# A change to a kernel

A Trainium2 kernel in Tile for eight cores. Each change is traced through the code before it is run; then its result is given, and at the end why.

## The reference

~~~python
import numpy as np
import jax
import jax.numpy as jnp
def _softmax(x, axis=-1):
    return jax.nn.softmax(x, axis=axis)
def _gelu(x):
    return jax.nn.gelu(x, approximate=True)
def _silu(x):
    return jax.nn.silu(x)
def _sigmoid(x):
    return jax.nn.sigmoid(x)
def _layernorm(x, axis=-1, eps=1e-05):
    m = jnp.mean(x, axis=axis, keepdims=True)
    v = jnp.var(x, axis=axis, keepdims=True)
    return (x - m) / jnp.sqrt(v + eps)
def _scatter_add(tgt, idx, src, axis=0):
    return tgt.at[idx].add(src)
def _segment_sum(src, seg, n):
    return jax.ops.segment_sum(src, seg, n)
kernel_name = 'mk_adj_resnorm_d1_adj_r2_423bc6'
def setup_float32(seed: int=0):
    np.random.seed(seed)
    _w = jnp.asarray
    def _rec_inputs():
        import jax
        import jax.numpy as jnp
        _gk = jax.random.key(0)
        x = -0.0001538 + 1 * jax.random.normal(jax.random.fold_in(_gk, 1), (16, 512, 384), jnp.float32)
        _a = jax.random.bernoulli(jax.random.fold_in(_gk, 2), 0.0078125, (16, 512, 512))
        _a = jnp.logical_or(_a, jnp.swapaxes(_a, -1, -2))
        _a = jnp.logical_or(_a, jnp.eye(512, dtype=bool))
        _af = _a.astype(jnp.float32)
        _af = _af * jax.random.uniform(jax.random.fold_in(_gk, 3), (16, 512, 512), jnp.float32, 0.05, 5.06092)
        adj = _af
        return (x, adj)
    x, adj = _rec_inputs()
    def _L0_gnn_setup():
        import jax, jax.numpy as jnp
        import numpy as np
        D_MODEL = 384
        NHEADS = 8
        D_FF = 1536
        B, N = (8, 512)
        EPS = 1e-06
        def _rmsnorm(x, alpha, gamma):
            x = x * jax.lax.rsqrt(jnp.mean(x * x, axis=-1, keepdims=True) + EPS)
            return alpha * x + gamma
        key = jax.random.key(0)
        ks = jax.random.split(key, 10)
        d, f = (D_MODEL, D_FF)
        s = 1.0 / np.sqrt(d)
        inp = {'x': jax.random.normal(ks[0], (B, N, d), dtype=jnp.float32), 'attn_bias': jax.random.normal(ks[1], (B, N, N), dtype=jnp.float32), 'wq': jax.random.normal(ks[2], (d, d), dtype=jnp.float32) * s, 'bq': jnp.zeros((d,), jnp.float32), 'wk': jax.random.normal(ks[3], (d, d), dtype=jnp.float32) * s, 'bk': jnp.zeros((d,), jnp.float32), 'wv': jax.random.normal(ks[4], (d, d), dtype=jnp.float32) * s, 'bv': jnp.zeros((d,), jnp.float32), 'wo': jax.random.normal(ks[5], (d, d), dtype=jnp.float32) * s, 'bo': jnp.zeros((d,), jnp.float32), 'w1': jax.random.normal(ks[6], (d, f), dtype=jnp.float32) * s, 'b1': jnp.zeros((f,), jnp.float32), 'w2': jax.random.normal(ks[7], (f, d), dtype=jnp.float32) * (1.0 / np.sqrt(f)), 'b2': jnp.zeros((d,), jnp.float32), 'alpha1': jnp.ones((d,), jnp.float32), 'gamma1': jnp.ones((d,), jnp.float32), 'alpha2': jnp.ones((d,), jnp.float32), 'gamma2': jnp.ones((d,), jnp.float32)}
        return inp
    _L0_gnn_all = _L0_gnn_setup()
    _L0_gnn_in = {k: v for k, v in _L0_gnn_all.items() if k in ('wq', 'bq', 'wk', 'bk', 'wv', 'bv', 'wo', 'bo', 'w1', 'b1', 'w2', 'b2', 'alpha1', 'gamma1', 'alpha2', 'gamma2')}
    del _L0_gnn_all
    return {'x': x, 'adj': adj, 'L0_gnn_wq': _L0_gnn_in['wq'], 'L0_gnn_bq': _L0_gnn_in['bq'], 'L0_gnn_wk': _L0_gnn_in['wk'], 'L0_gnn_bk': _L0_gnn_in['bk'], 'L0_gnn_wv': _L0_gnn_in['wv'], 'L0_gnn_bv': _L0_gnn_in['bv'], 'L0_gnn_wo': _L0_gnn_in['wo'], 'L0_gnn_bo': _L0_gnn_in['bo'], 'L0_gnn_w1': _L0_gnn_in['w1'], 'L0_gnn_b1': _L0_gnn_in['b1'], 'L0_gnn_w2': _L0_gnn_in['w2'], 'L0_gnn_b2': _L0_gnn_in['b2'], 'L0_gnn_alpha1': _L0_gnn_in['alpha1'], 'L0_gnn_gamma1': _L0_gnn_in['gamma1'], 'L0_gnn_alpha2': _L0_gnn_in['alpha2'], 'L0_gnn_gamma2': _L0_gnn_in['gamma2']}
def reference_float32(x, adj, L0_gnn_wq, L0_gnn_bq, L0_gnn_wk, L0_gnn_bk, L0_gnn_wv, L0_gnn_bv, L0_gnn_wo, L0_gnn_bo, L0_gnn_w1, L0_gnn_b1, L0_gnn_w2, L0_gnn_b2, L0_gnn_alpha1, L0_gnn_gamma1, L0_gnn_alpha2, L0_gnn_gamma2):
    import jax
    import jax.numpy as jnp
    def _L0_gnn_ref(x, attn_bias, wq, bq, wk, bk, wv, bv, wo, bo, w1, b1, w2, b2, alpha1, gamma1, alpha2, gamma2):
        import jax, jax.numpy as jnp
        import numpy as np
        D_MODEL = 384
        NHEADS = 8
        D_FF = 1536
        B, N = (8, 512)
        EPS = 1e-06
        def _rmsnorm(x, alpha, gamma):
            x = x * jax.lax.rsqrt(jnp.mean(x * x, axis=-1, keepdims=True) + EPS)
            return alpha * x + gamma
        b, n, d = x.shape
        h = NHEADS
        dh = d // h
        scaling = dh ** (-0.5)
        def split_heads(t):
            return t.reshape(b, n, h, dh).transpose(0, 2, 1, 3)
        q = split_heads(x @ wq + bq)
        k = split_heads(x @ wk + bk)
        v = split_heads(x @ wv + bv)
        scores = jnp.einsum('bhqd,bhkd->bhqk', q, k) * scaling
        scores = scores + attn_bias[:, None, :, :]
        attn = jax.nn.softmax(scores, axis=-1)
        ctx = jnp.einsum('bhij,bhjd->bhid', attn, v)
        ctx = ctx.transpose(0, 2, 1, 3).reshape(b, n, d)
        attn_out = ctx @ wo + bo
        x = _rmsnorm(x + attn_out, alpha1, gamma1)
        ff = jax.nn.silu(x @ w1 + b1) @ w2 + b2
        x = _rmsnorm(x + ff, alpha2, gamma2)
        return x
    x = _layernorm(x + _L0_gnn_ref(x, adj, L0_gnn_wq, L0_gnn_bq, L0_gnn_wk, L0_gnn_bk, L0_gnn_wv, L0_gnn_bv, L0_gnn_wo, L0_gnn_bo, L0_gnn_w1, L0_gnn_b1, L0_gnn_w2, L0_gnn_b2, L0_gnn_alpha1, L0_gnn_gamma1, L0_gnn_alpha2, L0_gnn_gamma2), axis=-1)
    return x
_drawn_inputs = setup_float32
def setup_float32(seed=0):
    import zlib
    import numpy as np
    out = dict(_drawn_inputs(seed))
    spreads = {'L0_gnn_bq': (0.0, 0.8),
     'L0_gnn_bk': (0.0, 0.8),
     'L0_gnn_bv': (0.0, 0.1),
     'L0_gnn_bo': (0.0, 0.1),
     'L0_gnn_b1': (0.0, 0.34),
     'L0_gnn_b2': (0.0, 0.1),
     'L0_gnn_alpha1': (1.0, 0.2),
     'L0_gnn_gamma1': (1.0, 0.2),
     'L0_gnn_alpha2': (1.0, 0.2),
     'L0_gnn_gamma2': (1.0, 0.2)}
    factors = {}
    for name, (base, spread) in spreads.items():
        noise = np.random.default_rng([zlib.crc32(name.encode()), seed]).standard_normal(out[name].shape)
        drawn = base * np.exp(spread * noise) if base else spread * noise
        out[name] = jnp.asarray(drawn.astype(out[name].dtype))
    for name, factor in factors.items():
        out[name] = (out[name] * factor).astype(out[name].dtype)
    return out
def setup_inputs():
    return {k: jnp.asarray(v).astype(jnp.bfloat16) for k, v in setup_float32(0).items()}
def reference(**inputs):
    out = reference_float32(**{k: v.astype(jnp.float32) for k, v in inputs.items()})
    return jax.tree.map(lambda v: v.astype(jnp.bfloat16), out)
~~~

## The kernel

This version passes the check below.

~~~python
from concourse import mybir
from concourse.libnrt import PhysicalAddress, get_dma_mask_from_physical, logical_to_physical_core_id
from concourse.masks import make_identity
AF = mybir.ActivationFunctionType
ALU = mybir.AluOpType
BF = mybir.dt.bfloat16
F32 = mybir.dt.float32
ET = mybir.EngineType
NB = 2
N = 512
D = 384
H = 8
DH = 48
F = 1536
KC = D // 128
FB = F // 128
TB = N // 128
EPS = 1e-6
LN_EPS = 1e-5
SCALE = DH ** -0.5
P = "L0_gnn_"
def input_shard_spec():
    c = ("core_a", "core_b", "hbm")
    return {"x": (c, None, None), "adj": (c, None, None)}
def _phys(logical, node):
    return logical_to_physical_core_id(logical, node, trn_type="TRN2")
class Kernel:
    def __init__(self, tc, ins, out):
        self.tc, self.nc, self.ins, self.out = tc, tc.nc, ins, out
    def mm(self, name):
        return self.ps.tile([128, 512], F32, name=name, tag="mm", bufs=3)
    def mmb(self, name):
        return self.ps.tile([128, 512], BF, name=name, tag="mm", bufs=3)
    def load_inputs(self):
        nc, ins, c = self.nc, self.ins, self.const
        self.x = [c.tile([128, TB, D], BF, name=f"x{b}") for b in range(NB)]
        self.adj = [c.tile([128, TB, N], BF, name=f"adj{b}") for b in range(NB)]
        self.ident = c.tile([128, 128], BF, name="ident")
        warm = c.tile([128, N], BF, name="warm")
        nc.vector.memset(warm[:], 0.0)
        make_identity(nc, self.ident[:])
        q = nc.sync
        def lx(b):
            q.dma_start(out=self.x[b][:], in_=ins["x"][b].rearrange("(j p) d -> p j d", p=128))
        def la(b):
            q.dma_start(out=self.adj[b][:], in_=ins["adj"][b].rearrange("(j p) k -> p j k", p=128))
        def lw(name, kc, n, pool=None, **kw):
            t = (c if pool is None else pool).tile([128, kc, n], BF, name=name, **kw)
            q.dma_start(out=t[:], in_=ins[P + name].rearrange("(c p) n -> p c n", p=128))
            return t
        lx(0)
        wq0 = lw("wq", KC, D, self.act, tag="hT", bufs=2)
        wk0 = lw("wk", KC, D, self.act, tag="hT", bufs=2)
        rows = c.tile([32, 128], BF, name="rows")
        nc.vector.memset(rows[:], 0.0)
        a = nc.scalar
        for i, nm in enumerate(("bq", "bk")):
            a.dma_start(
                out=rows[4 * i:4 * i + 4, :].rearrange("r (s e) -> r s e", s=2)[:, :, 0:DH],
                in_=ins[P + nm].rearrange("(r s e) -> r s e", s=2, e=DH),
            )
        a.dma_start(out=rows[8:20, :], in_=ins[P + "b1"].rearrange("(r e) -> r e", e=128))
        for i, nm in enumerate(("alpha1", "gamma1", "bv")):
            a.dma_start(out=rows[20 + 3 * i:23 + 3 * i, :], in_=ins[P + nm].rearrange("(r e) -> r e", e=128))
        la(0)
        self.wv = lw("wv", KC, D)
        self.wo = lw("wo", KC, D)
        bc = {}
        for nm in ("bo", "gamma2", "alpha1", "gamma1", "b2", "alpha2"):
            bc[nm] = c.tile([128, D], BF, name=nm + "_bc")
        self.bc = bc
        def lbc(*nms):
            for nm in nms:
                q.dma_start(out=bc[nm][:], in_=ins[P + nm][:].partition_broadcast(128))
        lbc("bo")
        lx(1)
        la(1)
        lbc("gamma2", "alpha1", "gamma1", "b2", "alpha2")
        self.w1 = lw("w1", KC, F)
        self.w2 = lw("w2", FB, D)
        wp = self.mm("warm_ps")
        for _ in range(9):
            nc.tensor.matmul(wp[:], lhsT=warm[:, 0:128], rhs=warm[:], start=True, stop=True)
        self.wq = c.tile([128, KC, H, 64], BF, name="wqp")
        self.wk = c.tile([128, KC, H, 64], BF, name="wkp")
        nc.vector.memset(self.wq[:, :, :, DH:64], 0.0)
        nc.vector.memset(self.wk[:, :, :, DH:64], 0.0)
        for src, dst in ((wq0, self.wq), (wk0, self.wk)):
            nc.vector.tensor_copy(dst[:, :, :, 0:DH], src[:].rearrange("p c (h e) -> p c h e", e=DH))
        pr = self.mmb("rows_ps")
        nc.tensor.transpose(pr[:, 0:32], rows[:], self.ident[0:32, 0:32])
        self.cols = c.tile([128, 32], F32, name="cols")
        nc.vector.tensor_copy(self.cols[:], pr[:, 0:32])
        self.bvc = c.tile([128, KC], BF, name="bvc")
        nc.vector.tensor_copy(self.bvc[:], pr[:, 26:29])
        self.nhalf = c.tile([128, TB], F32, name="nhalf")
        nc.vector.memset(self.nhalf[:], -0.5)
    def consts2(self):
        nc, c, bc = self.nc, self.const, self.bc
        cp = self.mm("cb_ps")
        for k in range(KC):
            nc.tensor.matmul(cp[:, 0:D], lhsT=self.bvc[:, k:k + 1].to_broadcast([128, 128]), rhs=self.wo[:, k, :], start=k == 0, stop=k == KC - 1)
        cb = c.tile([128, D], BF, name="cb")
        nc.vector.tensor_add(cb[:], cp[:, 0:D], bc["bo"][:])
        self.g1b2 = c.tile([128, D], BF, name="g1b2")
        self.xr, self.xg = [], []
        for b in range(NB):
            xr = c.tile([128, TB, D], BF, name=f"xr{b}")
            for t in range(TB):
                nc.gpsimd.tensor_add(xr[:, t], self.x[b][:, t], cb[:])
            self.xr.append(xr)
        nc.gpsimd.tensor_add(self.g1b2[:], bc["gamma1"][:], bc["b2"][:])
        for b in range(NB):
            for t in range(TB):
                nc.gpsimd.tensor_add(self.x[b][:, t], self.x[b][:, t], bc["gamma2"][:])
            self.xg.append(self.x[b])
    def qkv(self, b):
        nc = self.nc
        xT = self.act.tile([128, KC, N], BF, name="xT", tag="T", bufs=2)
        for c in range(KC):
            p = self.mmb("xT_ps")
            for j in range(TB):
                nc.tensor.transpose(p[:, j * 128:(j + 1) * 128], self.x[b][:, j, c * 128:(c + 1) * 128], self.ident[:])
            nc.vector.tensor_copy(xT[:, c, :], p[:])
        qT = self.act.tile([128, H // 2, N], BF, name="qT", bufs=2)
        kT = self.act.tile([128, H // 2, N], BF, name="kT", bufs=2)
        expA = self.act.tile([128, TB, N], BF, name="expA", bufs=2)
        va = self.act.tile([128, TB, H, DH + 1], BF, name="va", bufs=2)
        nc.gpsimd.memset(va[:, :, :, DH:DH + 1], 1.0)
        def proj(hp, w, dst, col, eng):
            p = self.mm("qk_ps")
            for c in range(KC):
                nc.tensor.matmul(p[:], lhsT=w[:, c, 2 * hp:2 * hp + 2, :].rearrange("p h e -> p (h e)"), rhs=xT[:, c, :], start=c == 0, stop=c == KC - 1)
            bias = self.cols[:, col + hp:col + hp + 1]
            if eng is nc.scalar:
                nc.scalar.activation(dst[:, hp, :], p[:], AF.Identity, bias=bias)
            else:
                nc.vector.tensor_scalar_add(dst[:, hp, :], p[:], bias)
        def adjt(kb):
            p = self.mmb("adjT_ps")
            for j in range(TB):
                nc.tensor.transpose(p[:, j * 128:(j + 1) * 128], self.adj[b][:, j, kb * 128:(kb + 1) * 128], self.ident[:])
            nc.scalar.activation(expA[:, kb, :], p[:], AF.Exp)
        def v(t):
            p = self.mm("v_ps")
            for c in range(KC):
                nc.tensor.matmul(p[:, 0:D], lhsT=xT[:, c, t * 128:(t + 1) * 128], rhs=self.wv[:, c, :], start=c == 0, stop=c == KC - 1)
            nc.vector.tensor_copy(va[:, t, :, 0:DH], p[:, 0:D].rearrange("p (h e) -> p h e", e=DH))
        for hp in range(H // 2):
            proj(hp, self.wq, qT, 0, nc.vector)
            proj(hp, self.wk, kT, 4, nc.scalar if b == 0 else nc.vector)
            adjt(hp)
            v(hp)
        return qT, kT, expA, va
    def attn(self, b, st, hp, ctx):
        nc = self.nc
        qT, kT, expA, va = st
        Ps = []
        for kb in range(TB):
            s = self.ps.tile([128, 2, 512], F32, name="s", tag="s", bufs=2)
            for hh in range(2):
                r = slice(64 * hh, 64 * hh + DH)
                nc.tensor.matmul(s[:, hh, :], lhsT=kT[r, hp, kb * 128:(kb + 1) * 128], rhs=qT[r, hp, :], start=True, stop=True)
            e = self.act.tile([128, 2, N], BF, name="e", bufs=4)
            nc.scalar.activation(e[:], s[:], AF.Exp, scale=SCALE)
            pt = self.act.tile([128, 2, N], BF, name="pt", bufs=8)
            nc.vector.tensor_mul(pt[:], e[:], expA[:, kb:kb + 1, :].to_broadcast([128, 2, N]))
            Ps.append(pt)
        pv = self.ps.tile([128, 2, TB, DH + 1], F32, name="pv", tag="pv", bufs=1)
        for hh in range(2):
            for t in range(TB):
                for kb in range(TB):
                    nc.tensor.matmul(pv[:, hh, t, :], lhsT=Ps[kb][:, hh, t * 128:(t + 1) * 128], rhs=va[:, kb, 2 * hp + hh, :], start=kb == 0, stop=kb == TB - 1)
        rz = self.sm.tile([128, 2, TB], F32, name="rz", bufs=2)
        nc.vector.reciprocal(rz[:], pv[:, :, :, DH])
        for hh in range(2):
            h = 2 * hp + hh
            nc.vector.tensor_mul(ctx[:, :, h * DH:(h + 1) * DH], pv[:, hh, :, 0:DH], rz[:, hh, :].unsqueeze(2).to_broadcast([128, TB, DH]))
    def rstd(self, ss, n, scale, eps, name):
        nc = self.nc
        v = self.sm.tile([128, TB], F32, name=name + "v", bufs=2)
        o = self.sm.tile([128, TB], F32, name=name + "o", bufs=2)
        nc.vector.tensor_scalar(out=v[:, 0:n], in0=ss, scalar1=scale, scalar2=eps, op0=ALU.mult, op1=ALU.add)
        nc.gpsimd.tensor_tensor(out=o[:, 0:n], in0=v[:, 0:n], in1=self.nhalf[:, 0:n], op=ALU.pow)
        return o
    def phase2a(self, b, ctx):
        nc = self.nc
        ctxT = self.act.tile([128, KC, N], BF, name="ctxT", tag="T", bufs=2)
        for c in range(KC):
            p = self.mmb("ctxT_ps")
            for t in range(TB):
                nc.tensor.transpose(p[:, t * 128:(t + 1) * 128], ctx[:, t, c * 128:(c + 1) * 128], self.ident[:])
            nc.vector.tensor_copy(ctxT[:, c, :], p[:])
        r = self.act.tile([128, TB, D], BF, name="r", bufs=1)
        xh = r
        u = self.act.tile([128, TB, D], BF, name="u", bufs=2)
        ss = self.sm.tile([128, TB], F32, name="ss", bufs=2)
        junk = self.act.tile([128, D], BF, name="junk", tag="junk2", bufs=1)
        for t in range(TB):
            p = self.mm("wo_ps")
            for c in range(KC):
                nc.tensor.matmul(p[:, 0:D], lhsT=ctxT[:, c, t * 128:(t + 1) * 128], rhs=self.wo[:, c, :], start=c == 0, stop=c == KC - 1)
            nc.vector.tensor_add(r[:, t], p[:, 0:D], self.xr[b][:, t])
            nc.scalar.activation(junk[:], r[:, t], AF.Square, accum_out=ss[:, t:t + 1])
        rs = self.rstd(ss[:], TB, 1.0 / D, EPS, "rs1")
        for t in range(TB):
            nc.vector.tensor_scalar_mul(xh[:, t], r[:, t], rs[:, t:t + 1])
        x1T = self.act.tile([128, KC, N], BF, name="x1T", tag="T", bufs=2)
        for c in range(KC):
            p = self.mmb("x1T_ps")
            for t in range(TB):
                nc.tensor.transpose(p[:, t * 128:(t + 1) * 128], xh[:, t, c * 128:(c + 1) * 128], self.ident[:])
            nc.vector.tensor_scalar(out=x1T[:, c, :], in0=p[:], scalar1=self.cols[:, 20 + c:21 + c], scalar2=self.cols[:, 23 + c:24 + c], op0=ALU.mult, op1=ALU.add)
        for t in range(TB):
            nc.gpsimd.tensor_mul(u[:, t], xh[:, t], self.bc["alpha1"][:])
            nc.gpsimd.tensor_add(u[:, t], u[:, t], self.g1b2[:])
        return x1T, u
    def ffn1(self, b, x1T):
        nc = self.nc
        hT = self.act.tile([128, FB, N], BF, name="hT", bufs=2)
        for f in range(FB):
            p = self.mm("f1_ps")
            for c in range(KC):
                nc.tensor.matmul(p[:], lhsT=self.w1[:, c, f * 128:(f + 1) * 128], rhs=x1T[:, c, :], start=c == 0, stop=c == KC - 1)
            nc.scalar.activation(hT[:, f, :], p[:], AF.Silu, bias=self.cols[:, 8 + f:9 + f])
        return hT
    def phase2b(self, b, hT, u, y, ts=range(TB)):
        nc = self.nc
        junk = self.act.tile([128, D], BF, name="junk2", bufs=1)
        for t in ts:
            p = self.mm("f2_ps")
            for f in range(FB):
                nc.tensor.matmul(p[:, 0:D], lhsT=hT[:, f, t * 128:(t + 1) * 128], rhs=self.w2[:, f, :], start=f == 0, stop=f == FB - 1)
            r2 = self.act.tile([128, D], BF, name="r2", bufs=2)
            nc.vector.tensor_add(r2[:], p[:, 0:D], u[:, t])
            ss = self.sm.tile([128, 1], F32, name="ss2", bufs=2)
            nc.scalar.activation(junk[:], r2[:], AF.Square, accum_out=ss[:])
            rs = self.rstd(ss[:], 1, 1.0 / D, EPS, "rs2")
            y0 = self.act.tile([128, D], BF, name="y0", bufs=2)
            nc.vector.scalar_tensor_tensor(out=y0[:], in0=r2[:], scalar=rs[:, 0:1], in1=self.bc["alpha2"][:], op0=ALU.mult, op1=ALU.mult)
            nc.vector.tensor_add(y0[:], y0[:], self.xg[b][:, t])
            st = self.sm.tile([128, 6], F32, name="st", bufs=2)
            mv = self.sm.tile([128, 2], F32, name="mv", bufs=2)
            nc.vector.bn_stats(out=st[:], in_=y0[:])
            nc.vector.bn_aggr(out=mv[:], in_=st[:])
            rs3 = self.rstd(mv[:, 1:2], 1, 1.0, LN_EPS, "rs3")
            nc.vector.tensor_scalar(out=y[:, t], in0=y0[:], scalar1=mv[:, 0:1], scalar2=rs3[:, 0:1], op0=ALU.subtract, op1=ALU.mult)
def kernel(tc, ins, outs):
    nc = tc.nc
    out = outs[0]
    pieces = [(0, 0, TB)] + [(1, t, t + 1) for t in range(TB)]
    with (
        tc.sbuf_pool(name="const", bufs=1) as const,
        tc.sbuf_pool(name="act", bufs=1) as act,
        tc.sbuf_pool(name="sm", bufs=1) as sm,
        tc.psum_pool(name="ps", bufs=1) as ps,
    ):
        k = Kernel(tc, ins, out)
        k.const, k.act, k.sm, k.ps = const, act, sm, ps
        pid = nc.sync.partition_id()
        y = [const.tile([128, e - s, D], BF, name=f"y{i}") for i, (b, s, e) in enumerate(pieces)]
        rx = [const.tile([128, 7, e - s, D], BF, name=f"rx{i}") for i, (b, s, e) in enumerate(pieces)]
        yb = [y[0], None]
        k.load_inputs()
        st0 = k.qkv(0)
        ctx = [act.tile([128, TB, D], BF, name=f"ctx{b}") for b in range(NB)]
        for hp in range(4):
            k.attn(0, st0, hp, ctx[0])
        st1 = k.qkv(1)
        k.consts2()
        for hp in range(4):
            k.attn(1, st1, hp, ctx[1])
        x1T0, u0 = k.phase2a(0, ctx[0])
        h0 = k.ffn1(0, x1T0)
        x1T1, u1 = k.phase2a(1, ctx[1])
        class Y1:
            def __getitem__(self, key):
                return y[1 + key[1]][:, 0]
        with tc.collective(replica_groups=[list(range(8))], shared_outs=[t[:] for t in rx], sems=5) as cc:
            def send(i, first=False):
                for arm in tc.SwitchCoreId([ET.Pool], n=256):
                    r = arm.logical % 8
                    base = arm.logical - r
                    if r == 0:
                        if first:
                            cc.wait_entry_barrier(synchronizes=[t[:] for t in rx])
                        continue
                    dp = _phys(base, arm.node_id_4)
                    pa = PhysicalAddress.from_phys(dp)
                    mask = get_dma_mask_from_physical(arm.pa.phys, dp)
                    cc.remote_dma(rx[i][:, r - 1], y[i][:], remote_sem=cc.sems[i], pid=pa.pnc, routing_id=pa.rid, dma_engine_mask=mask)
            k.phase2b(0, h0, u0, y[0])
            send(0, first=True)
            h1 = k.ffn1(1, x1T1)
            for t in range(TB):
                k.phase2b(1, h1, u1, Y1(), [t])
                send(1 + t)
            for arm in tc.SwitchCoreId([ET.Pool], n=256):
                if arm.logical % 8:
                    continue
                inc = sum(
                    get_dma_mask_from_physical(_phys(arm.logical + s, arm.node_id_4), arm.pa.phys).bit_count()
                    for s in range(1, 8)
                )
                for i in range(len(pieces)):
                    cc.wait_inc(cc.sems[i], inc, acquire=[rx[i][:]])
        for kk in tc.Switch({ET.SP: pid}, n=8):
            if kk:
                continue
            for i, (b, s, e) in enumerate(pieces):
                o = [out[NB * r + b].rearrange("(j p) d -> p j d", p=128)[:, s:e] for r in range(8)]
                nc.sync.dma_start(out=o[0], in_=y[i][:])
                for r in range(1, 8):
                    nc.sync.dma_start(out=o[r], in_=rx[i][:, r - 1])
~~~

## The check

Each version is built for the chip and then run in the instruction-level simulator with its race detector on. The run must end, and the outputs must be finite and agree with the reference within bounds. A version can fail by a data race, a semaphore race, a deadlock, NaN or inf, wrong values, a read of memory that it has not written, or a refusal by the build. The simulator fills memory that was never written with NaN and refuses most reads of bytes that still belong to an earlier tile. Tile gives a tile its slot at its first write; tiles of one tag take their slots in the order in which the code first writes them, while other ready work may be reordered; a deadlock over slots is found when the kernel is built.

## Change 1, to the kernel above

~~~diff
--- before.py
+++ after.py
@@ -1,3 +1,4 @@
+from contextlib import ExitStack
 from concourse import mybir
 from concourse.libnrt import PhysicalAddress, get_dma_mask_from_physical, logical_to_physical_core_id
 from concourse.masks import make_identity
@@ -34,7 +35,7 @@
     def load_inputs(self):
         nc, ins, c = self.nc, self.ins, self.const
         self.x = [c.tile([128, TB, D], BF, name=f"x{b}") for b in range(NB)]
-        self.adj = [c.tile([128, TB, N], BF, name=f"adj{b}") for b in range(NB)]
+        self.adj = [self.att.tile([128, TB, N], BF, name=f"adj{b}") for b in range(NB)]
         self.ident = c.tile([128, 128], BF, name="ident")
         warm = c.tile([128, N], BF, name="warm")
         nc.vector.memset(warm[:], 0.0)
@@ -109,6 +110,8 @@
             for t in range(TB):
                 nc.gpsimd.tensor_add(xr[:, t], self.x[b][:, t], cb[:])
             self.xr.append(xr)
+    def consts3(self):
+        nc, bc = self.nc, self.bc
         nc.gpsimd.tensor_add(self.g1b2[:], bc["gamma1"][:], bc["b2"][:])
         for b in range(NB):
             for t in range(TB):
@@ -122,10 +125,10 @@
             for j in range(TB):
                 nc.tensor.transpose(p[:, j * 128:(j + 1) * 128], self.x[b][:, j, c * 128:(c + 1) * 128], self.ident[:])
             nc.vector.tensor_copy(xT[:, c, :], p[:])
-        qT = self.act.tile([128, H // 2, N], BF, name="qT", bufs=2)
-        kT = self.act.tile([128, H // 2, N], BF, name="kT", bufs=2)
-        expA = self.act.tile([128, TB, N], BF, name="expA", bufs=2)
-        va = self.act.tile([128, TB, H, DH + 1], BF, name="va", bufs=2)
+        qT = self.att.tile([128, H // 2, N], BF, name="qT", bufs=2)
+        kT = self.att.tile([128, H // 2, N], BF, name="kT", bufs=2)
+        expA = self.att.tile([128, TB, N], BF, name="expA", bufs=2)
+        va = self.att.tile([128, TB, H, DH + 1], BF, name="va", bufs=2)
         nc.gpsimd.memset(va[:, :, :, DH:DH + 1], 1.0)
         def proj(hp, w, dst, col, eng):
             p = self.mm("qk_ps")
@@ -161,10 +164,11 @@
             for hh in range(2):
                 r = slice(64 * hh, 64 * hh + DH)
                 nc.tensor.matmul(s[:, hh, :], lhsT=kT[r, hp, kb * 128:(kb + 1) * 128], rhs=qT[r, hp, :], start=True, stop=True)
-            e = self.act.tile([128, 2, N], BF, name="e", bufs=4)
+            e = self.att.tile([128, 2, N], BF, name="e", bufs=6)
             nc.scalar.activation(e[:], s[:], AF.Exp, scale=SCALE)
-            pt = self.act.tile([128, 2, N], BF, name="pt", bufs=8)
-            nc.vector.tensor_mul(pt[:], e[:], expA[:, kb:kb + 1, :].to_broadcast([128, 2, N]))
+            pt = self.att.tile([128, 2, N], BF, name="pt", bufs=10)
+            eng = nc.gpsimd if kb == 1 and hp % 2 == 0 else nc.vector
+            eng.tensor_mul(pt[:], e[:], expA[:, kb:kb + 1, :].to_broadcast([128, 2, N]))
             Ps.append(pt)
         pv = self.ps.tile([128, 2, TB, DH + 1], F32, name="pv", tag="pv", bufs=1)
         for hh in range(2):
@@ -191,9 +195,8 @@
             for t in range(TB):
                 nc.tensor.transpose(p[:, t * 128:(t + 1) * 128], ctx[:, t, c * 128:(c + 1) * 128], self.ident[:])
             nc.vector.tensor_copy(ctxT[:, c, :], p[:])
-        r = self.act.tile([128, TB, D], BF, name="r", bufs=1)
+        r = self.act.tile([128, TB, D], BF, name="r", bufs=2)
         xh = r
-        u = self.act.tile([128, TB, D], BF, name="u", bufs=2)
         ss = self.sm.tile([128, TB], F32, name="ss", bufs=2)
         junk = self.act.tile([128, D], BF, name="junk", tag="junk2", bufs=1)
         for t in range(TB):
@@ -211,10 +214,14 @@
             for t in range(TB):
                 nc.tensor.transpose(p[:, t * 128:(t + 1) * 128], xh[:, t, c * 128:(c + 1) * 128], self.ident[:])
             nc.vector.tensor_scalar(out=x1T[:, c, :], in0=p[:], scalar1=self.cols[:, 20 + c:21 + c], scalar2=self.cols[:, 23 + c:24 + c], op0=ALU.mult, op1=ALU.add)
+        return x1T, xh
+    def resid(self, xh):
+        nc = self.nc
+        u = self.act.tile([128, TB, D], BF, name="u", bufs=2)
         for t in range(TB):
             nc.gpsimd.tensor_mul(u[:, t], xh[:, t], self.bc["alpha1"][:])
             nc.gpsimd.tensor_add(u[:, t], u[:, t], self.g1b2[:])
-        return x1T, u
+        return u
     def ffn1(self, b, x1T):
         nc = self.nc
         hT = self.act.tile([128, FB, N], BF, name="hT", bufs=2)
@@ -254,25 +261,33 @@
         tc.sbuf_pool(name="act", bufs=1) as act,
         tc.sbuf_pool(name="sm", bufs=1) as sm,
         tc.psum_pool(name="ps", bufs=1) as ps,
+        ExitStack() as stack,
     ):
         k = Kernel(tc, ins, out)
         k.const, k.act, k.sm, k.ps = const, act, sm, ps
         pid = nc.sync.partition_id()
         y = [const.tile([128, e - s, D], BF, name=f"y{i}") for i, (b, s, e) in enumerate(pieces)]
-        rx = [const.tile([128, 7, e - s, D], BF, name=f"rx{i}") for i, (b, s, e) in enumerate(pieces)]
-        yb = [y[0], None]
+        attpool = tc.sbuf_pool(name="att", bufs=1)
+        k.att = attpool.__enter__()
         k.load_inputs()
         st0 = k.qkv(0)
         ctx = [act.tile([128, TB, D], BF, name=f"ctx{b}") for b in range(NB)]
+        k.consts2()
         for hp in range(4):
             k.attn(0, st0, hp, ctx[0])
         st1 = k.qkv(1)
-        k.consts2()
-        for hp in range(4):
-            k.attn(1, st1, hp, ctx[1])
-        x1T0, u0 = k.phase2a(0, ctx[0])
+        k.consts3()
+        k.attn(1, st1, 0, ctx[1])
+        k.attn(1, st1, 1, ctx[1])
+        x1T0, xh0 = k.phase2a(0, ctx[0])
+        k.attn(1, st1, 2, ctx[1])
+        k.attn(1, st1, 3, ctx[1])
         h0 = k.ffn1(0, x1T0)
-        x1T1, u1 = k.phase2a(1, ctx[1])
+        x1T1, xh1 = k.phase2a(1, ctx[1])
+        u0 = k.resid(xh0)
+        attpool.__exit__(None, None, None)
+        rxpool = stack.enter_context(tc.sbuf_pool(name="rxp", bufs=1))
+        rx = [rxpool.tile([128, 7, e - s, D], BF, name=f"rx{i}") for i, (b, s, e) in enumerate(pieces)]
         class Y1:
             def __getitem__(self, key):
                 return y[1 + key[1]][:, 0]
@@ -292,6 +307,7 @@
             k.phase2b(0, h0, u0, y[0])
             send(0, first=True)
             h1 = k.ffn1(1, x1T1)
+            u1 = k.resid(xh1)
             for t in range(TB):
                 k.phase2b(1, h1, u1, Y1(), [t])
                 send(1 + t)
~~~

### Trace

1. Hunks in order.
   - `ExitStack` is imported.
   - `adj`, `qT`, `kT`, `expA`, `va`, `e` and `pt` move to a pool `att`; `e` goes from 4 to 6 slots and `pt` from 8 to 10.
   - `consts2` is split; its tail becomes `consts3` (g1b2, and x += gamma2 in place).
   - One `pt` multiply (kb == 1, even hp) goes to `nc.gpsimd`.
   - `r` gets 2 slots. `u` moves to `resid`, and `phase2a` returns `xh`.
   - In `kernel`, `consts2` comes before batch 0's attention, and `phase2a(0)` sits between batch 1's attn 1 and 2.
   - `att` closes before the collective, `rx` is placed in a later pool `rxp`, unused `yb` goes, and `u1` is built after `ffn1(1)`.

2. Names. `consts3` binds `nc, bc` and otherwise uses `self.g1b2`, `self.x` and `self.xg`. `self.g1b2 = c.tile(...)` and `self.xr, self.xg = [], []` stay in `consts2`, which runs first. `k.att` is set before `load_inputs`, its first user. `xh0`, `xh1`, `u0` and `u1` are each assigned before use. `rx` is built before `tc.collective(... shared_outs=[t[:] for t in rx]`. All names resolve.

3. Does the early `consts2` read unwritten bytes? It reads `self.bvc`, `self.wo`, `bc["bo"]` and both x tiles. `load_inputs` issues writers for all of them, and Tile tracks those writes, so the readers wait. `cb_ps` takes one of three `mm` slots and is released by `tensor_add(cb[:], ...)`. Its three matmuls form one group, start at k=0 and stop at k=2. No unwritten read arises here.

4. Does the in-place x += gamma2 in `consts3` spoil a reader? Original x is needed by the transposes in `qkv(0)` and `qkv(1)` and by the xr adds. All are traced before `k.consts3()`, so the in-place write is a WAR after them. The later reader is `self.xg[b][:, t]` in `phase2b`, which wants the sum. `g1b2` is written in `consts3` and first read in `resid(xh0)`, later in the code. The values keep their order.

5. Is the Pool multiply legal and equal? The call is `eng.tensor_mul(pt[:], e[:], expA[:, kb:kb + 1, :].to_broadcast([128, 2, N]))`. Output and inputs are bf16 SBUF tiles over 128 partitions, with a zero step in a free dimension. The Trainium skill's PSUM page bars GpSimd from PSUM; `s` in PSUM is read by ScalarE only, into `e`. So no Pool operand is in PSUM.
   - By the GPSIMD page, consecutive Pool instructions do not synchronise the cores. This multiply reads and writes the same partitions, its inputs come from ScalarE, and Tile generates the semaphores. No stale cross-partition read.

6. Slots of `e` and `pt` by hand. Each attn call takes four of each.
   - hp=0 uses pt slots 0–3, hp=1 uses 4–7, hp=2 uses 8, 9, 0, 1. Reuse of slots 0 and 1 waits on hp=0's PV matmuls, earlier in the code.
   - The eighth call, batch 1 hp=3, is tiles 28–31, slots 8, 9, 0, 1. Slots 8 and 9 were last held by tiles 18 and 19 (call four) and 0 and 1 by tiles 20 and 21 (call five), all consumed earlier.
   - `e` has six slots: tile 6 takes tile 0's slot, whose reader is hp=0's first multiply.
   - Pool work ahead of the multiply is the xr adds, which wait on `cb` and x loads and never on `pt`. No cycle here.

7. Tag `T`, two slots. First writes go xT0, xT1, ctxT0, x1T0, ctxT1, x1T1. ctxT0 needs xT0 free (ended in `qkv(0)`) and x1T0 needs xT1 free (ended in `qkv(1)`). `phase2a(0)` now precedes attn 2 and 3 of batch 1, but these do not read xT1. ctxT1 takes ctxT0's slot, finished by the wo matmuls. x1T1 takes x1T0's, whose last reader is `ffn1(0)`, and that call still stands before `phase2a(1)`. Every release precedes its claimant.

8. Does `xh0` survive until `resid(xh0)`, which comes after `phase2a(1)` writes its own `r`? With one slot that would be a wait on a later reader. The new `bufs=2` gives r0 and r1 separate slots, and nothing takes a third. xh1 is read after `ffn1(1)` and keeps its slot. `u` takes two slots for two tiles. `bufs=2` closes the question. `hT` holds wq0, wk0, then h0, h1; the weight copies finish early.

9. PSUM. `s` has 2×2 banks, `pv` 2·4·49·4 = 1568 bytes in one bank, `mm` three banks: eight in total, unchanged. `phase2a(0)` in mid-attention uses only `mm`. The `pv` groups run one after another on TensorE as before.

10. Space. Added slots: e 2·2048, pt 2·2048, r 3072, together 11264 bytes. `rx` is 7·8·384·2 = 43008 bytes. `att` is adj 8192 + q/k/expA 24576 + va 6272 + e 12288 + pt 20480 = 71808. `rx` fits in what `att` leaves, so the peak falls by 31744 bytes. Pools open and close in stack order: att leaves before rxp enters, and `stack` closes ahead of `ps`.

11. The new hazard: can a peer write core 0's `rx` while core 0 still reads `att` there? Formerly `rx` was a private const tile. Locally, every `att` reader (attn of both batches, `adjt`) is traced before `attpool.__exit__`, so `rx`'s first claim must wait for their release.
    - Across cores, the senders call `cc.remote_dma(rx[i][:, r - 1], y[i][:], ...)` with no printed wait of their own. The tiles are declared in `shared_outs`, and core 0's arm runs `cc.wait_entry_barrier(synchronizes=[t[:] for t in rx])`. A collective sends ready signals for which its peers wait, and the declared `rx` tiles tie that entry to their storage. The internals of `remote_dma` are not printed, so this is the least visible point. The printed lines do not show an unguarded path.

12. Can the entry deadlock? Core 0's readiness depends on attention finishing, which needs nothing from a peer. The senders need `phase2b` of their own and that readiness; `wait_inc` comes last on core 0. The order is acyclic. Per piece, five semaphores serve five pieces, with `inc` summed over s=1..7, untouched. The output copies read `rx` after `acquire=[rx[i][:]]` and inside the open `rxp`.

13. Weighing. Names, slots, PSUM, Pool operands and in-place x all close. The riskiest new access is the remote write into `rx` over former `att` bytes, closed by `shared_outs` and the pool release. If that were insufficient, a data race would be the first failure. The forecast is a pass.

Verdict before the run: it passes the check (chance of passing: 77 in 100).

### Result

The version passed the check.

## Why change 1 passed

A near version gave wrong values:

~~~text
AssertionError: relative error 2.661836e-01 > 2e-2
assert 0.2661836095604605 < 0.02
~~~

From that version to this one:

~~~diff
--- before.py
+++ after.py
@@ -111,4 +111,6 @@
                 nc.gpsimd.tensor_add(xr[:, t], self.x[b][:, t], cb[:])
             self.xr.append(xr)
+    def consts3(self):
+        nc, bc = self.nc, self.bc
         nc.gpsimd.tensor_add(self.g1b2[:], bc["gamma1"][:], bc["b2"][:])
         for b in range(NB):
@@ -275,4 +277,5 @@
             k.attn(0, st0, hp, ctx[0])
         st1 = k.qkv(1)
+        k.consts3()
         k.attn(1, st1, 0, ctx[1])
         k.attn(1, st1, 1, ctx[1])
~~~

The easiest place to break is the in-place update `nc.gpsimd.tensor_add(self.x[b][:, t], self.x[b][:, t], bc["gamma2"][:])`. Placed ahead of `qkv(1)`, it overwrites the input that `qkv(1)` still has to transpose from `self.x[b][:, j, c * 128:(c + 1) * 128]`.

Change 1 moves `k.consts2()` ahead of batch 0's attention, hence ahead of `st1 = k.qkv(1)`. The near version kept the update inside `consts2`. Tile follows code order, so the transposes of batch 1 properly waited for the write and read x + gamma2. q, k and v of batch 1 came from the wrong input: no race, no NaN, only the message's `relative error 2.661836e-01 > 2e-2`. Batch 0 was transposed before the call, and `xr` is formed from x before the update in either version.

The lines that differ, `def consts3(self):` and `k.consts3()` after `st1 = k.qkv(1)`, put the update behind the last reader of plain x and ahead of `phase2b`, which wants the sum through `self.xg[b][:, t]`. In the passing kernel before the change, `k.consts2()` itself stood after `qkv(1)`. The rule comes from the code: a reader traced after an in-place write gets the new value.

On a chip. No chip run of this version is shown, and a pass in the simulator leaves that open.

The trace in hindsight. The forecast was right; step 4 decided it. Step 6 has false words: tiles 18 and 19 "(call four)" belong to call five (tiles 16–19), and 20 and 21 "(call five)" to call six (20–23). Its "Pool work ahead of the multiply is the xr adds" is also too narrow: the `va` memsets, the `consts3` adds and, before batch 1's hp=2, the `ALU.pow` of `phase2a(0)` come first. None of these needs a later `pt`, so its conclusion stands.

Step 11 rested on the unprinted internals of `remote_dma` and the entry barrier; the pass settles that doubt for the simulator only. Step 13 ranked that access riskiest, while the run shown points at the in-place x.

To carry over. When a block holding an in-place update is moved earlier, list each later reader of the old value and check that the update still comes after the last of them; automatic dependency tracking orders the accesses as written and will not flag the wrong value.
